# Reordering the last block's first-tile MLP rounds and moving the wait that guards the output column in PSUM

A Trainium2 kernel in raw Bass, reviewed for correctness before it was run.

## The reference

~~~python
import numpy as np
import jax
import jax.numpy as jnp
def _softmax(x, axis=-1):
    return jax.nn.softmax(x, axis=axis)
def _gelu(x):
    return jax.nn.gelu(x, approximate=True)
def _silu(x):
    return jax.nn.silu(x)
def _sigmoid(x):
    return jax.nn.sigmoid(x)
def _layernorm(x, axis=-1, eps=1e-05):
    m = jnp.mean(x, axis=axis, keepdims=True)
    v = jnp.var(x, axis=axis, keepdims=True)
    return (x - m) / jnp.sqrt(v + eps)
def _scatter_add(tgt, idx, src, axis=0):
    return tgt.at[idx].add(src)
def _segment_sum(src, seg, n):
    return jax.ops.segment_sum(src, seg, n)
kernel_name = 'mk_dlrm_tower_d1_rec_r8_3367c5'
def setup_inputs(seed: int=0):
    np.random.seed(seed)
    _w = jnp.asarray
    def _rec_inputs():
        import jax
        import jax.numpy as jnp
        _tk = jax.random.key(seed)
        dense_ctx = jax.random.normal(jax.random.fold_in(_tk, 190), (2048, 16), jnp.float32)
        ids = jnp.stack([jax.random.randint(jax.random.fold_in(_tk, 200 + f), (2048,), 0, v, jnp.int32) for f, v in enumerate([1250, 12500, 12500, 1000, 1000, 1000, 125000, 1000, 1250, 12500, 12500, 1250, 12500, 1000, 1250, 1250, 1250, 12500, 12500, 1000, 1000, 1000, 1250, 12500, 1250, 1250, 1250, 1250, 1250, 1000, 1250, 1250])], axis=1)
        tbl_0 = 0.05 * jax.random.normal(jax.random.fold_in(_tk, 500 + 0), (1250, 128), jnp.float32)
        tbl_1 = 0.05 * jax.random.normal(jax.random.fold_in(_tk, 500 + 1), (12500, 128), jnp.float32)
        tbl_2 = 0.05 * jax.random.normal(jax.random.fold_in(_tk, 500 + 2), (12500, 128), jnp.float32)
        tbl_3 = 0.05 * jax.random.normal(jax.random.fold_in(_tk, 500 + 3), (1000, 128), jnp.float32)
        tbl_4 = 0.05 * jax.random.normal(jax.random.fold_in(_tk, 500 + 4), (1000, 128), jnp.float32)
        tbl_5 = 0.05 * jax.random.normal(jax.random.fold_in(_tk, 500 + 5), (1000, 128), jnp.float32)
        tbl_6 = 0.05 * jax.random.normal(jax.random.fold_in(_tk, 500 + 6), (125000, 128), jnp.float32)
        tbl_7 = 0.05 * jax.random.normal(jax.random.fold_in(_tk, 500 + 7), (1000, 128), jnp.float32)
        tbl_8 = 0.05 * jax.random.normal(jax.random.fold_in(_tk, 500 + 8), (1250, 128), jnp.float32)
        tbl_9 = 0.05 * jax.random.normal(jax.random.fold_in(_tk, 500 + 9), (12500, 128), jnp.float32)
        tbl_10 = 0.05 * jax.random.normal(jax.random.fold_in(_tk, 500 + 10), (12500, 128), jnp.float32)
        tbl_11 = 0.05 * jax.random.normal(jax.random.fold_in(_tk, 500 + 11), (1250, 128), jnp.float32)
        tbl_12 = 0.05 * jax.random.normal(jax.random.fold_in(_tk, 500 + 12), (12500, 128), jnp.float32)
        tbl_13 = 0.05 * jax.random.normal(jax.random.fold_in(_tk, 500 + 13), (1000, 128), jnp.float32)
        tbl_14 = 0.05 * jax.random.normal(jax.random.fold_in(_tk, 500 + 14), (1250, 128), jnp.float32)
        tbl_15 = 0.05 * jax.random.normal(jax.random.fold_in(_tk, 500 + 15), (1250, 128), jnp.float32)
        tbl_16 = 0.05 * jax.random.normal(jax.random.fold_in(_tk, 500 + 16), (1250, 128), jnp.float32)
        tbl_17 = 0.05 * jax.random.normal(jax.random.fold_in(_tk, 500 + 17), (12500, 128), jnp.float32)
        tbl_18 = 0.05 * jax.random.normal(jax.random.fold_in(_tk, 500 + 18), (12500, 128), jnp.float32)
        tbl_19 = 0.05 * jax.random.normal(jax.random.fold_in(_tk, 500 + 19), (1000, 128), jnp.float32)
        tbl_20 = 0.05 * jax.random.normal(jax.random.fold_in(_tk, 500 + 20), (1000, 128), jnp.float32)
        tbl_21 = 0.05 * jax.random.normal(jax.random.fold_in(_tk, 500 + 21), (1000, 128), jnp.float32)
        tbl_22 = 0.05 * jax.random.normal(jax.random.fold_in(_tk, 500 + 22), (1250, 128), jnp.float32)
        tbl_23 = 0.05 * jax.random.normal(jax.random.fold_in(_tk, 500 + 23), (12500, 128), jnp.float32)
        tbl_24 = 0.05 * jax.random.normal(jax.random.fold_in(_tk, 500 + 24), (1250, 128), jnp.float32)
        tbl_25 = 0.05 * jax.random.normal(jax.random.fold_in(_tk, 500 + 25), (1250, 128), jnp.float32)
        tbl_26 = 0.05 * jax.random.normal(jax.random.fold_in(_tk, 500 + 26), (1250, 128), jnp.float32)
        tbl_27 = 0.05 * jax.random.normal(jax.random.fold_in(_tk, 500 + 27), (1250, 128), jnp.float32)
        tbl_28 = 0.05 * jax.random.normal(jax.random.fold_in(_tk, 500 + 28), (1250, 128), jnp.float32)
        tbl_29 = 0.05 * jax.random.normal(jax.random.fold_in(_tk, 500 + 29), (1000, 128), jnp.float32)
        tbl_30 = 0.05 * jax.random.normal(jax.random.fold_in(_tk, 500 + 30), (1250, 128), jnp.float32)
        tbl_31 = 0.05 * jax.random.normal(jax.random.fold_in(_tk, 500 + 31), (1250, 128), jnp.float32)
        _rk = jax.random.fold_in(_tk, 7)
        W_top1 = 0.0441942 * jax.random.normal(jax.random.fold_in(_tk, 801), (512, 512), jnp.float32)
        W_top2 = 0.0441942 * jax.random.normal(jax.random.fold_in(_tk, 802), (512, 256), jnp.float32)
        W_top3 = 0.0625 * jax.random.normal(jax.random.fold_in(_tk, 803), (256, 1), jnp.float32)
        b_top1 = jnp.zeros((512,), jnp.float32)
        b_top2 = jnp.zeros((256,), jnp.float32)
        return (dense_ctx, ids, tbl_0, tbl_1, tbl_2, tbl_3, tbl_4, tbl_5, tbl_6, tbl_7, tbl_8, tbl_9, tbl_10, tbl_11, tbl_12, tbl_13, tbl_14, tbl_15, tbl_16, tbl_17, tbl_18, tbl_19, tbl_20, tbl_21, tbl_22, tbl_23, tbl_24, tbl_25, tbl_26, tbl_27, tbl_28, tbl_29, tbl_30, tbl_31, W_top1, b_top1, W_top2, b_top2, W_top3)
    dense_ctx, ids, tbl_0, tbl_1, tbl_2, tbl_3, tbl_4, tbl_5, tbl_6, tbl_7, tbl_8, tbl_9, tbl_10, tbl_11, tbl_12, tbl_13, tbl_14, tbl_15, tbl_16, tbl_17, tbl_18, tbl_19, tbl_20, tbl_21, tbl_22, tbl_23, tbl_24, tbl_25, tbl_26, tbl_27, tbl_28, tbl_29, tbl_30, tbl_31, W_top1, b_top1, W_top2, b_top2, W_top3 = _rec_inputs()
    def _L0_rec_setup():
        import jax, jax.numpy as jnp
        import numpy as np
        N_FEATS = 32
        EMBED_D = 128
        BATCH = 2048
        SELF_INTERACTION = False
        key = jax.random.key(seed)
        x = jax.random.normal(key, (BATCH, N_FEATS, EMBED_D), dtype=jnp.float32)
        return {'x': x}
    _L0_rec_all = _L0_rec_setup()
    _L0_rec_in = {k: v for k, v in _L0_rec_all.items() if k in ()}
    del _L0_rec_all
    return {'dense_ctx': dense_ctx, 'ids': ids, 'tbl_0': tbl_0, 'tbl_1': tbl_1, 'tbl_2': tbl_2, 'tbl_3': tbl_3, 'tbl_4': tbl_4, 'tbl_5': tbl_5, 'tbl_6': tbl_6, 'tbl_7': tbl_7, 'tbl_8': tbl_8, 'tbl_9': tbl_9, 'tbl_10': tbl_10, 'tbl_11': tbl_11, 'tbl_12': tbl_12, 'tbl_13': tbl_13, 'tbl_14': tbl_14, 'tbl_15': tbl_15, 'tbl_16': tbl_16, 'tbl_17': tbl_17, 'tbl_18': tbl_18, 'tbl_19': tbl_19, 'tbl_20': tbl_20, 'tbl_21': tbl_21, 'tbl_22': tbl_22, 'tbl_23': tbl_23, 'tbl_24': tbl_24, 'tbl_25': tbl_25, 'tbl_26': tbl_26, 'tbl_27': tbl_27, 'tbl_28': tbl_28, 'tbl_29': tbl_29, 'tbl_30': tbl_30, 'tbl_31': tbl_31, 'W_top1': W_top1, 'b_top1': b_top1, 'W_top2': W_top2, 'b_top2': b_top2, 'W_top3': W_top3}
def reference(dense_ctx, ids, tbl_0, tbl_1, tbl_2, tbl_3, tbl_4, tbl_5, tbl_6, tbl_7, tbl_8, tbl_9, tbl_10, tbl_11, tbl_12, tbl_13, tbl_14, tbl_15, tbl_16, tbl_17, tbl_18, tbl_19, tbl_20, tbl_21, tbl_22, tbl_23, tbl_24, tbl_25, tbl_26, tbl_27, tbl_28, tbl_29, tbl_30, tbl_31, W_top1, b_top1, W_top2, b_top2, W_top3):
    import jax
    import jax.numpy as jnp
    def _L0_rec_ref(x):
        import jax, jax.numpy as jnp
        import numpy as np
        N_FEATS = 32
        EMBED_D = 128
        BATCH = 2048
        SELF_INTERACTION = False
        B, N, D = x.shape
        dot = jnp.einsum('bnd,bmd->bnm', x, x)
        k = 0 if SELF_INTERACTION else 1
        iu, ju = jnp.triu_indices(N, k=k)
        flat = dot[:, iu, ju]
        return flat
    e = jnp.stack([tbl_0[ids[:, 0]], tbl_1[ids[:, 1]], tbl_2[ids[:, 2]], tbl_3[ids[:, 3]], tbl_4[ids[:, 4]], tbl_5[ids[:, 5]], tbl_6[ids[:, 6]], tbl_7[ids[:, 7]], tbl_8[ids[:, 8]], tbl_9[ids[:, 9]], tbl_10[ids[:, 10]], tbl_11[ids[:, 11]], tbl_12[ids[:, 12]], tbl_13[ids[:, 13]], tbl_14[ids[:, 14]], tbl_15[ids[:, 15]], tbl_16[ids[:, 16]], tbl_17[ids[:, 17]], tbl_18[ids[:, 18]], tbl_19[ids[:, 19]], tbl_20[ids[:, 20]], tbl_21[ids[:, 21]], tbl_22[ids[:, 22]], tbl_23[ids[:, 23]], tbl_24[ids[:, 24]], tbl_25[ids[:, 25]], tbl_26[ids[:, 26]], tbl_27[ids[:, 27]], tbl_28[ids[:, 28]], tbl_29[ids[:, 29]], tbl_30[ids[:, 30]], tbl_31[ids[:, 31]]], axis=1)
    z = _L0_rec_ref(e)
    z = z.reshape(z.shape[0], -1)
    h = jnp.concatenate([z, dense_ctx], axis=1)
    h = jnp.maximum(h @ W_top1 + b_top1, 0.0)
    h = jnp.maximum(h @ W_top2 + b_top2, 0.0)
    y = h @ W_top3
    return y
_drawn_inputs = setup_inputs
def setup_inputs(seed=0):
    import zlib
    import numpy as np
    out = dict(_drawn_inputs(seed))
    spreads = {'b_top1': (0.0, 0.1), 'b_top2': (0.0, 0.1)}
    factors = {}
    for name, (base, spread) in spreads.items():
        noise = np.random.default_rng([zlib.crc32(name.encode()), seed]).standard_normal(out[name].shape)
        drawn = base * np.exp(spread * noise) if base else spread * noise
        out[name] = jnp.asarray(drawn.astype(out[name].dtype))
    for name, factor in factors.items():
        out[name] = (out[name] * factor).astype(out[name].dtype)
    return out
~~~

## The kernel before

This version passed the check below.

~~~python
from contextlib import ExitStack
import concourse.bass as bass
from concourse import mybir
F32 = mybir.dt.float32
F16 = mybir.dt.float16
F32R = mybir.dt.float32r
I32 = mybir.dt.int32
ALU = mybir.AluOpType
ACT = mybir.ActivationFunctionType
P = 128
BATCH = 2048
FEATS = 32
DENSE = 16
TILES = BATCH // P
BLOCK_TILES = 2
BLOCKS = TILES // BLOCK_TILES
BS = BLOCK_TILES * P
LAST = BLOCKS - 1
FIRST_TILE = slice(0, P)
SECOND_TILE = slice(P, BS)
GROUP = 4
LOOKED = (3, 4, 5, 7, 13, 19, 20, 21, 29, 0)
CHUNKS = (8,) * 9 + (10,)
RP = 125
MAX_CHUNKS = max(CHUNKS)
GATHERED = tuple(f for f in range(FEATS) if f not in LOOKED)
ORDER = GATHERED + LOOKED
NG = len(GATHERED)
NL = len(LOOKED)
RING = 3
RAW = 3
FIRST_TURNS = 4
GROUPS = -(-NG // GROUP)
EARLY_ONEHOTS = RING + 4
CHUNK_AT = [sum(CHUNKS[:j]) for j in range(NL + 1)]
SLOT_CHUNKS = [max(CHUNKS[j::RING]) for j in range(RING)]
SLOT_AT = [sum(SLOT_CHUNKS[:j]) for j in range(RING + 1)]
ALIKE = [(j, j + CHUNKS.count(CHUNKS[j])) for j in range(NL) if j == 0 or CHUNKS[j] != CHUNKS[j - 1]]
assert NL % 2 == 0
LOOKED_BANKS = NL // 2
QUADS = 4
QT = P // QUADS
PLANES = 5
LAYOUT = (
    ((0, 32, 0, 5), (1, 32, 5, 5), (2, 32, 10, 5), (3, 32, 30, 2)),
    ((0, 20, 15, 5), (1, 25, 20, 5), (2, 30, 25, 5), (3, 15, 10, 5)),
    ((1, 5, 0, 5), (2, 10, 5, 5)),
)
LAYOUT_STEPS = len(LAYOUT)
DENSE_ROW = 25
DENSE_PLANE = 2
DENSE_PLANES = PLANES - DENSE_PLANE
H1 = 512
H2 = 256
C1 = H1 // P
C2 = H2 // P
SECOND_TURNS = C1 - (GROUPS - FIRST_TURNS)
assert SECOND_TURNS + 4 == GROUPS
DMA = 16
def group(g):
    return range(g * GROUP, min((g + 1) * GROUP, NG))
def turns_after_lookup(j):
    return [j // 2] if j % 2 == 1 and j // 2 < FIRST_TURNS else []
def turns_after_chunk(c):
    return ((0, FIRST_TURNS + c),) if FIRST_TURNS + c < GROUPS else ((1, FIRST_TURNS + c - GROUPS),)
def build(nc, ids, lookup_ids, lookup_counts, row_counts, first_rows, tables, dense, eye, w1, b1, w2, b2, w3, out):
    with ExitStack() as ctx:
        def sb(name, shape, dt=F32):
            return ctx.enter_context(nc.sbuf_tensor(name, shape, dt))
        def pb(name, shape):
            return ctx.enter_context(nc.psum_tensor(name, shape, F32))
        def sem(name):
            return ctx.enter_context(nc.semaphore(name))
        ids_sb = sb("ids_sb", [P, TILES, FEATS], I32)
        counts_sb = sb("counts_sb", [P, 2, FEATS])
        rows_all = sb("rows_all", [P, TILES, FEATS], I32)
        rows = [sb(f"rows{h}", [P, FEATS], I32) for h in range(2)]
        gathered = sb("gathered", [P, 2, NG, P])
        lookup_counts_sb = sb("lookup_counts_sb", [BLOCKS * NL, 2])
        lookup_row = sb("lookup_row", [BLOCKS * NL, BS], F16)
        lookup_rows = nc.dram_tensor("lookup_rows", (BLOCKS, NL * BS), F16).ap()
        row_sb = sb("row_sb", [P, NL, BS], F16)
        first_rows_sb = sb("first_rows_sb", [P, len(ALIKE)])
        onehot = sb("onehot", [P, SLOT_AT[RING], BS], F32R)
        high = sb("high", [P, CHUNK_AT[NL] * P], F32R)
        low = sb("low", [P, CHUNK_AT[NL] * P], F32R)
        embT = sb("embT", [P, BS, FEATS])
        pairs = sb("pairs", [P, PLANES, BS])
        lookup_sb = pairs[0:BLOCKS * NL, 0, :].bitcast(I32)
        lookup_wrapped = pairs[0:BLOCKS * NL, 1, :]
        wrapped = pairs[:, 2:4, :].rearrange("p r b -> p (r b)").rearrange("p (t f) -> p t f", f=FEATS)
        eye_sb = sb("eye_sb", [P, P])
        w1_place = sb("w1_place", [P, RAW * MAX_CHUNKS * P])
        w1_sb = w1_place[:, 0:PLANES * H1].rearrange("p (r n) -> p r n", r=PLANES)
        raw = w1_place[0:RP].rearrange("p (s n) -> p s n", s=RAW)
        w2_sb = sb("w2_sb", [P, C1, H2])
        w3_sb = sb("w3_sb", [P, C2])
        b1_sb = sb("b1_sb", [P, C1])
        b2_sb = sb("b2_sb", [P, C2])
        h1T = sb("h1T", [P, C1, BS])
        h2T = sb("h2T", [P, C2, BS])
        y_sb = sb("y_sb", [P, TILES])
        dots = pb("dots", [P, QT, FEATS])
        trans = [pb(f"trans{k}", [P, GROUP, P]) for k in range(2)]
        hidden = [pb(f"hidden{k}", [P, H1]) for k in range(2)]
        looked = [pb(f"looked{k}", [P, 2, BS]) for k in range(2)]
        y_ps = hidden[0][:, BS:BS + BLOCK_TILES]
        ids_loaded = sem("ids_loaded")
        lookup_ids_loaded = sem("lookup_ids_loaded")
        index_step = sem("index_step")
        rows_ready = sem("rows_ready")
        lookup_step = sem("lookup_step")
        lookup_stored = sem("lookup_stored")
        row_loaded = sem("row_loaded")
        rows_shifted = sem("rows_shifted")
        first_rows_loaded = sem("first_rows_loaded")
        raw_loaded = [sem(f"raw_loaded{k}") for k in range(RAW)]
        high_done = sem("high_done")
        low_done = sem("low_done")
        onehot_ready = sem("onehot_ready")
        lookups = sem("lookups")
        looked_free = sem("looked_free")
        admitted = sem("admitted")
        eye_loaded = sem("eye_loaded")
        dense_in = sem("dense_in")
        weights_loaded = sem("weights_loaded")
        got = [[sem(f"got{h}_{q}") for q in range(GROUPS)] for h in range(2)]
        turned = sem("turned")
        trans_free = sem("trans_free")
        dotted = sem("dotted")
        under_dve = sem("under_dve")
        under_act = sem("under_act")
        pairs_dve = sem("pairs_dve")
        pairs_act = sem("pairs_act")
        layer_out = sem("layer_out")
        relu_done = sem("relu_done")
        y_out = sem("y_out")
        y_moved = sem("y_moved")
        stored = sem("stored")
        def move_dots(copy, h, s, step):
            for c, n, m, cols in step:
                inst = copy(
                    pairs[32 * c:32 * c + n, 0:cols, h * P + s * QT:h * P + (s + 1) * QT].rearrange("p r t -> p t r"),
                    dots[32 * s:32 * s + n, :, m:m + cols])
            return inst
        block = ctx.enter_context(nc.Block())
        @block.sync
        def _(sp):
            sp.dma_start(ids_sb[:], ids.rearrange("(p t) f -> p t f", t=TILES)).then_inc(ids_loaded, DMA)
            sp.dma_start(lookup_sb, lookup_ids).then_inc(lookup_ids_loaded, DMA)
            for j, f in enumerate(LOOKED):
                if j >= RAW:
                    sp.wait_ge(low_done, j - RAW + 1)
                src = tables[f].rearrange("(p c) d -> p (c d)", c=CHUNKS[j])
                for p0, p1 in ((0, RP // 16 * 16), (RP // 16 * 16, RP)):
                    sp.dma_start(raw[p0:p1, j % RAW, 0:CHUNKS[j] * P], src[p0:p1, :]).then_inc(raw_loaded[j % RAW], DMA)
            sp.wait_ge(low_done, NL)
            for dst, src in ((w1_sb, w1), (w2_sb[:], w2), (w3_sb[:], w3), (b1_sb[:], b1), (b2_sb[:], b2)):
                sp.dma_start(dst, src).then_inc(weights_loaded, DMA)
            def load_dense(k):
                sp.wait_ge(dotted, 2 * k + 1)
                sp.dma_start(pairs[96 + DENSE_ROW:P, DENSE_PLANE:, :],
                             dense[bass.ds(k, 1), :, :, :].rearrange("o n r b -> (o n) r b")).then_inc(dense_in, DMA)
            with sp.Fori(0, LAST) as k:
                sp.wait_ge(onehot_ready, NL * (k + 1))
                sp.dma_start(row_sb[:], lookup_rows[bass.ds(k + 1, 1), :].broadcast_to([P, NL * BS]).rearrange(
                    "p (j b) -> p j b", j=NL)).then_inc(row_loaded, DMA)
                load_dense(k)
            load_dense(LAST)
            sp.wait_ge(y_moved, BLOCKS + 1)
            sp.dma_start(out.rearrange("(p t) o -> p (t o)", t=TILES), y_sb[:]).then_inc(stored, DMA)
            sp.wait_ge(stored, DMA)
        @block.gpsimd
        def _(pool):
            def one_block(k, first):
                for h in range(BLOCK_TILES):
                    pool.wait_ge(rows_ready, 2 * k + (h + 1))
                    pool.sem_inc(admitted)
                    for q in range(GROUPS):
                        if not first:
                            pool.wait_ge(turned, 2 * GROUPS * (k - 1) + (GROUPS * h + q + 1))
                            pool.sem_inc(admitted)
                        for g in group(q):
                            f = GATHERED[g]
                            nc.gpsimd.indirect_dma_start(
                                out=gathered[:, h, g, :], out_offset=None, in_=tables[f],
                                in_offset=bass.IndirectOffsetOnAxis(ap=rows[h][:, f:f + 1], axis=0),
                            ).then_inc(got[h][q], DMA)
            one_block(0, True)
            with pool.Fori(1, BLOCKS) as k:
                one_block(k, False)
        @block.vector
        def _(dve):
            dve.sem_inc(y_moved)
            step = 0
            def tile_rows(step, t0, t1):
                nrows, last = (counts_sb[:, n:n + 1, :].broadcast_to([P, t1 - t0, FEATS]) for n in range(2))
                nc.vector.scalar_tensor_tensor(wrapped[:, t0:t1], ids_sb[:, t0:t1], 0.0, nrows, ALU.is_lt,
                                               ALU.mult).then_inc(index_step, 1)
                dve.wait_ge(index_step, step + 1)
                nc.vector.tensor_tensor(wrapped[:, t0:t1], wrapped[:, t0:t1], ids_sb[:, t0:t1],
                                        ALU.add).then_inc(index_step, 1)
                dve.wait_ge(index_step, step + 2)
                nc.vector.scalar_tensor_tensor(rows_all[:, t0:t1], wrapped[:, t0:t1], 0.0, last, ALU.max,
                                               ALU.min).then_inc(index_step, 1)
                dve.wait_ge(index_step, step + 3)
            dve.wait_ge(ids_loaded, 2 * DMA)
            tile_rows(0, 0, 2)
            for h in range(2):
                nc.vector.tensor_copy(rows[h][:], rows_all[:, h, :]).then_inc(rows_ready, 1)
            dve.wait_ge(lookup_ids_loaded, 2 * DMA)
            nc.vector.tensor_scalar(lookup_wrapped, lookup_sb, 0.0, lookup_counts_sb[:, 0:1], ALU.is_lt,
                                    ALU.mult).then_inc(lookup_step, 1)
            dve.wait_ge(lookup_step, 1)
            nc.vector.tensor_tensor(lookup_wrapped, lookup_wrapped, lookup_sb, ALU.add).then_inc(lookup_step, 1)
            dve.wait_ge(lookup_step, 2)
            nc.vector.tensor_scalar(lookup_row[:], lookup_wrapped, 0.0, lookup_counts_sb[:, 1:2], ALU.max,
                                    ALU.min).then_inc(lookup_step, 1)
            tile_rows(3, 2, TILES)
            dve.wait_ge(lookup_step, 3)
            nc.vector.memset(pairs[96:P, DENSE_PLANE:, :], 0.0).then_inc(pairs_dve, 1)
            def split_low(j):
                dve.wait_ge(high_done, j + 1)
                part = slice(CHUNK_AT[j] * P, CHUNK_AT[j + 1] * P)
                nc.vector.tensor_tensor(low[0:RP, part], raw[:, j % RAW, 0:CHUNKS[j] * P],
                                        high[0:RP, part].bitcast(F32), ALU.subtract).then_inc(low_done, 1)
            def make_onehot(j):
                for c in range(CHUNKS[j]):
                    inst = nc.vector.tensor_scalar(onehot[0:RP, SLOT_AT[j % RING] + c, :], row_sb[0:RP, j, :],
                                                   float(c), None, ALU.is_equal)
                inst.then_inc(onehot_ready, 1)
            def next_rows(k, h):
                for q in range(GROUPS):
                    dve.wait_ge(got[h][q], len(group(q)) * DMA * (k + 1))
                nc.vector.tensor_copy(rows[h][:], rows_all[:, bass.ds(2 * k + (2 + h), 1), :].rearrange(
                    "p o f -> p (o f)")).then_inc(rows_ready, 1)
            def other_onehots(k):
                for j in range(EARLY_ONEHOTS, NL):
                    dve.wait_ge(lookups, NL * k + (j - RING + 1))
                    make_onehot(j)
            def first_onehots(k, after_lookups=True):
                dve.wait_ge(row_loaded, DMA * (k + 1))
                for n, (j0, j1) in enumerate(ALIKE):
                    inst = nc.vector.tensor_scalar(row_sb[:, j0:j1, :], row_sb[:, j0:j1, :],
                                                   first_rows_sb[:, n:n + 1], None, ALU.subtract)
                inst.then_inc(rows_shifted, 1)
                dve.wait_ge(rows_shifted, k + 1)
                if after_lookups:
                    dve.wait_ge(lookups, NL * k)
                for j in range(RING):
                    make_onehot(j)
            def next_onehot(k, j):
                dve.wait_ge(lookups, NL * k + (j - RING + 1))
                make_onehot(j)
            def wait_dots(k, h):
                dve.wait_ge(dotted, 2 * k + (h + 1))
            def move_quad(k, h, s):
                for n, step in enumerate(LAYOUT):
                    inst = move_dots(nc.vector.tensor_copy, h, s, step)
                    if n < LAYOUT_STEPS - 1:
                        inst.then_inc(under_dve, 1)
                        dve.wait_ge(under_dve, (LAYOUT_STEPS - 1) * (4 * k + (2 * h + s)) + (n + 1))
                    elif s == 1:
                        inst.then_inc(pairs_dve, 1)
            def move_results(k):
                dve.wait_ge(y_out, k + 1)
                nc.vector.tensor_copy(y_sb[:, bass.ds(2 * k, 2)], y_ps).then_inc(y_moved, 1)
            def dots_and_onehots(k):
                wait_dots(k, 1)
                move_quad(k, 1, 0)
                next_onehot(k + 1, RING + 2)
                next_onehot(k + 1, RING + 3)
                move_quad(k, 1, 1)
            for j in range(RING):
                split_low(j)
            dve.wait_ge(first_rows_loaded, DMA)
            first_onehots(0, False)
            for j in range(RING, NL):
                split_low(j)
                dve.wait_ge(lookups, j - RING + 1)
                make_onehot(j)
            next_rows(0, 0)
            first_onehots(1)
            wait_dots(0, 0)
            move_quad(0, 0, 0)
            move_quad(0, 0, 1)
            next_onehot(1, RING)
            next_onehot(1, RING + 1)
            dots_and_onehots(0)
            next_rows(0, 1)
            with dve.Fori(1, LAST) as k:
                other_onehots(k)
                next_rows(k, 0)
                first_onehots(k + 1)
                wait_dots(k, 0)
                move_quad(k, 0, 0)
                move_quad(k, 0, 1)
                next_onehot(k + 1, RING)
                move_results(k - 1)
                next_onehot(k + 1, RING + 1)
                dots_and_onehots(k)
                next_rows(k, 1)
            other_onehots(LAST)
            wait_dots(LAST, 0)
            move_quad(LAST, 0, 0)
            move_quad(LAST, 0, 1)
            move_results(LAST - 1)
            wait_dots(LAST, 1)
            move_quad(LAST, 1, 0)
            move_quad(LAST, 1, 1)
            move_results(LAST)
        @block.scalar
        def _(act):
            act.dma_start(counts_sb[:], row_counts).then_inc(ids_loaded, DMA)
            act.dma_start(lookup_counts_sb[:], lookup_counts).then_inc(lookup_ids_loaded, DMA)
            act.dma_start(first_rows_sb[:], first_rows).then_inc(first_rows_loaded, DMA)
            act.dma_start(eye_sb[:], eye).then_inc(eye_loaded, DMA)
            act.sem_inc(pairs_act)
            act.sem_inc(trans_free, 2)
            act.sem_inc(looked_free, 2)
            def round_high(j):
                act.wait_ge(raw_loaded[j % RAW], 2 * DMA * (j // RAW + 1))
                nc.scalar.copy(high[0:RP, CHUNK_AT[j] * P:CHUNK_AT[j + 1] * P],
                               raw[:, j % RAW, 0:CHUNKS[j] * P]).then_inc(high_done, 1)
            round_high(0)
            act.wait_ge(lookup_step, 3)
            act.dma_start(lookup_rows.rearrange("k (j b) -> (k j) b", j=NL), lookup_row[:]).then_inc(lookup_stored, DMA)
            round_high(1)
            round_high(2)
            act.wait_ge(lookup_stored, DMA)
            act.dma_start(row_sb[:], lookup_rows[0:1, :].broadcast_to([P, NL * BS]).rearrange(
                "p (j b) -> p j b", j=NL)).then_inc(row_loaded, DMA)
            round_high(3)
            def move_turned(k, h, g):
                act.wait_ge(turned, 2 * GROUPS * k + (GROUPS * h + g + 1))
                places = group(g)
                nc.scalar.copy(
                    embT[:, h * P:(h + 1) * P, places[0]:places[-1] + 1].rearrange("p b f -> p f b"),
                    trans[g % 2][:, 0:len(places), :]).then_inc(trans_free, 1)
            def move_looked(k, j):
                act.wait_ge(lookups, NL * k + (j + 1))
                nc.scalar.copy(embT[:, :, NG + j - 1:NG + j + 1].rearrange("p b f -> p f b"),
                               looked[j // 2 % 2][:]).then_inc(looked_free, 1)
            def lookups_and_turns(k, with_highs=False):
                for j in range(NL):
                    if with_highs and j + RING + 1 < NL:
                        round_high(j + RING + 1)
                    if j % 2 == 1 and (with_highs or j > 1):
                        move_looked(k, j)
                    for g in turns_after_lookup(j):
                        move_turned(k, 0, g)
            def relu(rnd, u, cols=slice(0, BS)):
                c, (dst, bias) = (u, (h1T, b1_sb)) if u < C1 else (u - C1, (h2T, b2_sb))
                act.wait_ge(layer_out, (C1 + C2) * rnd + (u + 1))
                nc.scalar.activation(dst[:, c, cols], hidden[u % 2][:, cols], ACT.Relu,
                                     bias=bias[:, c:c + 1]).then_inc(relu_done, 1)
            def wait_dots(k, h):
                act.wait_ge(dotted, 2 * k + (h + 1))
            def move_quad(k, h, s):
                for n, step in enumerate(LAYOUT):
                    inst = move_dots(nc.scalar.copy, h, s, step)
                    if n < LAYOUT_STEPS - 1:
                        inst.then_inc(under_act, 1)
                        act.wait_ge(under_act, (LAYOUT_STEPS - 1) * (4 * k + (2 * h + s - 2)) + (n + 1))
                    elif s == 3:
                        inst.then_inc(pairs_act, 1)
            def layers_and_turns(k):
                for c in range(C1):
                    relu(k - 1, c)
                    for h, g in turns_after_chunk(c):
                        move_turned(k, h, g)
                wait_dots(k, 0)
                move_quad(k, 0, 2)
                move_quad(k, 0, 3)
                move_turned(k, 1, SECOND_TURNS)
                relu(k - 1, C1)
                move_turned(k, 1, SECOND_TURNS + 1)
                relu(k - 1, C1 + 1)
                move_turned(k, 1, SECOND_TURNS + 2)
                move_turned(k, 1, SECOND_TURNS + 3)
            def second_dots(k):
                wait_dots(k, 1)
                move_looked(k + 1, 1)
                move_quad(k, 1, 2)
                move_quad(k, 1, 3)
            lookups_and_turns(0, True)
            for g in range(FIRST_TURNS, GROUPS):
                move_turned(0, 0, g)
            wait_dots(0, 0)
            move_quad(0, 0, 2)
            move_quad(0, 0, 3)
            for g in range(GROUPS):
                move_turned(0, 1, g)
            second_dots(0)
            act.wait_ge(weights_loaded, 5 * DMA)
            with act.Fori(1, LAST) as k:
                lookups_and_turns(k)
                layers_and_turns(k)
                second_dots(k)
            lookups_and_turns(LAST)
            layers_and_turns(LAST)
            wait_dots(LAST, 1)
            move_quad(LAST, 1, 2)
            for c in range(C1 // 2):
                relu(LAST, c, FIRST_TILE)
            move_quad(LAST, 1, 3)
            for u in range(C1 // 2, C1 + C2):
                relu(LAST, u, FIRST_TILE)
            for u in range(C1 + C2):
                relu(BLOCKS, u, SECOND_TILE)
        @block.tensor
        def _(pe):
            pe.wait_ge(eye_loaded, DMA)
            def look_up(k, j):
                bank, half = j // 2 % 2, j % 2
                if half == 0:
                    pe.wait_ge(looked_free, LOOKED_BANKS * k + (j // 2 + 1 + (LOOKED_BANKS % 2 if j == 0 else 0)))
                pe.wait_ge(onehot_ready, NL * k + (j + 1))
                for c in range(CHUNKS[j]):
                    at = (CHUNK_AT[j] + c) * P
                    for part in (high, low):
                        inst = nc.tensor.matmul(looked[bank][:, half, :], part[0:RP, at:at + P],
                                                onehot[0:RP, SLOT_AT[j % RING] + c, :],
                                                start=(c == 0 and part is high),
                                                stop=(c == CHUNKS[j] - 1 and part is low))
                inst.then_inc(lookups, 1)
            def turn(k, h, g):
                pe.wait_ge(got[h][g], len(group(g)) * DMA * (k + 1))
                pe.wait_ge(trans_free, 2 * GROUPS * k + (GROUPS * h + g + 1))
                for j, place in enumerate(group(g)):
                    inst = nc.tensor.transpose(trans[g % 2][:, j, :], gathered[:, h, place, :], eye_sb[:])
                inst.then_inc(turned, 1)
            def dot(k, h):
                pe.wait_ge(looked_free, LOOKED_BANKS * k + (LOOKED_BANKS + 2))
                pe.wait_ge(trans_free, 2 * GROUPS * k + (GROUPS * (h + 1) + 2))
                pe.wait_ge(pairs_dve, 2 * k + (h + 1))
                pe.wait_ge(pairs_act, 2 * k + (h + 1))
                for t in range(QT):
                    for s in range(QUADS):
                        e = embT[:, h * P + s * QT + t, :]
                        inst = nc.tensor.matmul(dots[32 * s:32 * s + 32, t, :], e, e, start=True, stop=True)
                inst.then_inc(dotted, 1)
            def layer1(rnd, c, cols=slice(0, BS)):
                if c >= 2:
                    pe.wait_ge(relu_done, (C1 + C2) * rnd + (c - 1))
                for r in range(PLANES):
                    inst = nc.tensor.matmul(hidden[c % 2][:, cols], w1_sb[:, r, c * P:(c + 1) * P],
                                            pairs[:, r, cols], start=(r == 0), stop=(r == PLANES - 1))
                inst.then_inc(layer_out, 1)
            def layer2(rnd, c, cols=slice(0, BS)):
                pe.wait_ge(relu_done, (C1 + C2) * rnd + C1)
                for r in range(C1):
                    inst = nc.tensor.matmul(hidden[c % 2][:, cols], w2_sb[:, r, c * P:(c + 1) * P],
                                            h1T[:, r, cols], start=(r == 0), stop=(r == C1 - 1))
                inst.then_inc(layer_out, 1)
            def layer3(rnd):
                pe.wait_ge(relu_done, (C1 + C2) * (rnd + 1))
                for h in range(BLOCK_TILES):
                    for r in range(C2):
                        inst = nc.tensor.matmul(y_ps[:, h:h + 1], h2T[:, r, h * P:(h + 1) * P], w3_sb[:, r:r + 1],
                                                start=(r == 0), stop=(r == C2 - 1))
                inst.then_inc(y_out, 1)
            def wait_pairs(tiles, blocks):
                pe.wait_ge(pairs_dve, tiles + 1)
                pe.wait_ge(pairs_act, tiles + 1)
                pe.wait_ge(dense_in, DMA * blocks)
            for j in range(NL):
                pe.wait_ge(low_done, j + 1)
                look_up(0, j)
                for g in turns_after_lookup(j):
                    turn(0, 0, g)
            for g in range(FIRST_TURNS, GROUPS):
                turn(0, 0, g)
            dot(0, 0)
            for g in range(GROUPS):
                if g == GROUPS - 1:
                    look_up(1, 0)
                turn(0, 1, g)
            look_up(1, 1)
            dot(0, 1)
            pe.wait_ge(weights_loaded, 5 * DMA)
            def block_before(k):
                for j in range(1, NL):
                    if j > 1:
                        look_up(k, j)
                    for g in turns_after_lookup(j):
                        turn(k, 0, g)
                wait_pairs(2 * k, k)
                pe.wait_ge(y_moved, k)
                for c in range(C1):
                    layer1(k - 1, c)
                    for h, g in turns_after_chunk(c):
                        turn(k, h, g)
                dot(k, 0)
                turn(k, 1, SECOND_TURNS)
                layer2(k - 1, 0)
                turn(k, 1, SECOND_TURNS + 1)
                layer2(k - 1, 1)
            with pe.Fori(1, LAST) as k:
                block_before(k)
                look_up(k + 1, 0)
                turn(k, 1, SECOND_TURNS + 2)
                layer3(k - 1)
                turn(k, 1, SECOND_TURNS + 3)
                look_up(k + 1, 1)
                dot(k, 1)
            block_before(LAST)
            turn(LAST, 1, SECOND_TURNS + 2)
            layer3(LAST - 1)
            turn(LAST, 1, SECOND_TURNS + 3)
            dot(LAST, 1)
            wait_pairs(TILES - 1, BLOCKS)
            pe.wait_ge(y_moved, BLOCKS)
            for c in range(C1):
                layer1(LAST, c, FIRST_TILE)
            for c in range(C2):
                layer2(LAST, c, FIRST_TILE)
            wait_pairs(TILES, BLOCKS)
            pe.wait_ge(relu_done, (C1 + C2) * BLOCKS)
            for c in range(C1):
                layer1(BLOCKS, c, SECOND_TILE)
            for c in range(C2):
                layer2(BLOCKS, c, SECOND_TILE)
            layer3(BLOCKS)
def pair_rows():
    import numpy as np
    lies = {}
    for step in LAYOUT:
        for c, n, m, cols in step:
            for row in range(n):
                for r in range(cols):
                    lies[32 * c + row, r] = (row, m + r)
    where = {f: n for n, f in enumerate(ORDER)}
    first = {}
    for at, pair in lies.items():
        first.setdefault(frozenset(pair), at)
    place = np.full((P, PLANES), -1)
    at = 0
    for a in range(FEATS):
        for b in range(a + 1, FEATS):
            place[first[frozenset((where[a], where[b]))]] = at
            at += 1
    for i in range(DENSE):
        place[96 + DENSE_ROW + i // DENSE_PLANES, DENSE_PLANE + i % DENSE_PLANES] = at + i
    return place
def kernel(**inputs):
    import concourse.bacc as bacc
    import numpy as np
    from concourse.bass_utils import run_bass_kernel_spmd
    tables = [np.ascontiguousarray(inputs[f"tbl_{f}"]) for f in range(FEATS)]
    w_top1 = np.asarray(inputs["W_top1"])
    counts = np.array([t.shape[0] for t in tables], np.float32)
    arrays = {
        "ids": np.ascontiguousarray(inputs["ids"]),
        "lookup_ids": np.ascontiguousarray(
            np.asarray(inputs["ids"])[:, LOOKED].reshape(P, BLOCKS, BLOCK_TILES, NL).transpose(1, 3, 2, 0)
        ).reshape(BLOCKS * NL, BS),
        "lookup_counts": np.tile(np.stack([counts, counts - 1], 1)[list(LOOKED)], (BLOCKS, 1)),
        "first_rows": np.arange(P, dtype=np.float32)[:, None] * np.array([CHUNKS[j] for j, _ in ALIKE], np.float32),
        "row_counts": np.ascontiguousarray(np.broadcast_to(np.stack([counts, counts - 1]), (P, 2, FEATS))),
        "dense": np.ascontiguousarray(np.pad(
            np.asarray(inputs["dense_ctx"]).reshape(P, BLOCKS, BLOCK_TILES, DENSE).transpose(1, 3, 2, 0),
            ((0, 0), (0, (32 - DENSE_ROW) * DENSE_PLANES - DENSE), (0, 0), (0, 0)))
        ).reshape(BLOCKS, 32 - DENSE_ROW, DENSE_PLANES, BS),
        "eye": np.eye(P, dtype=np.float32),
        "w1": np.ascontiguousarray(np.pad(w_top1, ((0, 1), (0, 0)))[pair_rows()]),
        "b1": np.ascontiguousarray(np.asarray(inputs["b_top1"]).reshape(C1, P).T),
        "w2": np.ascontiguousarray(np.asarray(inputs["W_top2"]).reshape(C1, P, H2).transpose(1, 0, 2)),
        "b2": np.ascontiguousarray(np.asarray(inputs["b_top2"]).reshape(C2, P).T),
        "w3": np.ascontiguousarray(np.asarray(inputs["W_top3"]).reshape(C2, P).T),
    }
    for f, table in enumerate(tables):
        arrays[f"tbl_{f}"] = table
    nc = bacc.Bacc("TRN2", target_bir_lowering=False, num_devices=1)
    ap = {n: nc.dram_tensor(n, a.shape, mybir.dt.from_np(a.dtype), kind="ExternalInput").ap()
          for n, a in arrays.items()}
    out = nc.dram_tensor("y", (BATCH, 1), F32, kind="ExternalOutput").ap()
    build(nc, ap["ids"], ap["lookup_ids"], ap["lookup_counts"], ap["row_counts"], ap["first_rows"],
          [ap[f"tbl_{f}"] for f in range(FEATS)], ap["dense"], ap["eye"],
          ap["w1"], ap["b1"], ap["w2"], ap["b2"], ap["w3"], out)
    return run_bass_kernel_spmd(nc, [arrays], core_ids=[0]).results[0]["y"]
~~~

## The change

The kernel's tail is shortened by starting the last block's first-tile MLP before the second tile's dot products. Chunks 0 and 1 of layer 1 fill tensor-engine time around `layer3(LAST - 1, LAST)` and the last transpose group, and the scalar engine runs their ReLUs there. The wait on `y_moved` moves from the head of layer 1 into `layer3`, the only code that overwrites `y_ps`. The early layer 1 chunks get their own `relu_done` waits because `layer3` no longer stands before chunk 0.

~~~diff
--- before.py
+++ after.py
@@ -376,9 +376,8 @@
                 relu(k - 1, C1)
                 move_turned(k, 1, SECOND_TURNS + 1)
                 relu(k - 1, C1 + 1)
                 move_turned(k, 1, SECOND_TURNS + 2)
-                move_turned(k, 1, SECOND_TURNS + 3)
             def second_dots(k):
                 wait_dots(k, 1)
                 move_looked(k + 1, 1)
                 move_quad(k, 1, 2)
@@ -395,18 +394,22 @@
             act.wait_ge(weights_loaded, 5 * DMA)
             with act.Fori(1, LAST) as k:
                 lookups_and_turns(k)
                 layers_and_turns(k)
+                move_turned(k, 1, SECOND_TURNS + 3)
                 second_dots(k)
             lookups_and_turns(LAST)
             layers_and_turns(LAST)
+            relu(LAST, 0, FIRST_TILE)
+            move_turned(LAST, 1, SECOND_TURNS + 3)
+            relu(LAST, 1, FIRST_TILE)
             wait_dots(LAST, 1)
             move_quad(LAST, 1, 2)
-            for c in range(C1 // 2):
+            for c in range(2, C1):
                 relu(LAST, c, FIRST_TILE)
             move_quad(LAST, 1, 3)
-            for u in range(C1 // 2, C1 + C2):
-                relu(LAST, u, FIRST_TILE)
+            for c in range(C2):
+                relu(LAST, C1 + c, FIRST_TILE)
             for u in range(C1 + C2):
                 relu(BLOCKS, u, SECOND_TILE)
         @block.tensor
         def _(pe):
@@ -440,9 +443,9 @@
                         e = embT[:, h * P + s * QT + t, :]
                         inst = nc.tensor.matmul(dots[32 * s:32 * s + 32, t, :], e, e, start=True, stop=True)
                 inst.then_inc(dotted, 1)
             def layer1(rnd, c, cols=slice(0, BS)):
-                if c >= 2:
+                if c >= 2 or rnd is LAST:
                     pe.wait_ge(relu_done, (C1 + C2) * rnd + (c - 1))
                 for r in range(PLANES):
                     inst = nc.tensor.matmul(hidden[c % 2][:, cols], w1_sb[:, r, c * P:(c + 1) * P],
                                             pairs[:, r, cols], start=(r == 0), stop=(r == PLANES - 1))
@@ -452,10 +455,11 @@
                 for r in range(C1):
                     inst = nc.tensor.matmul(hidden[c % 2][:, cols], w2_sb[:, r, c * P:(c + 1) * P],
                                             h1T[:, r, cols], start=(r == 0), stop=(r == C1 - 1))
                 inst.then_inc(layer_out, 1)
-            def layer3(rnd):
-                pe.wait_ge(relu_done, (C1 + C2) * (rnd + 1))
+            def layer3(k, rounds):
+                pe.wait_ge(relu_done, (C1 + C2) * rounds)
+                pe.wait_ge(y_moved, k + 1)
                 for h in range(BLOCK_TILES):
                     for r in range(C2):
                         inst = nc.tensor.matmul(y_ps[:, h:h + 1], h2T[:, r, h * P:(h + 1) * P], w3_sb[:, r:r + 1],
                                                 start=(r == 0), stop=(r == C2 - 1))
@@ -485,9 +489,8 @@
                         look_up(k, j)
                     for g in turns_after_lookup(j):
                         turn(k, 0, g)
                 wait_pairs(2 * k, k)
-                pe.wait_ge(y_moved, k)
                 for c in range(C1):
                     layer1(k - 1, c)
                     for h, g in turns_after_chunk(c):
                         turn(k, h, g)
@@ -499,20 +502,21 @@
             with pe.Fori(1, LAST) as k:
                 block_before(k)
                 look_up(k + 1, 0)
                 turn(k, 1, SECOND_TURNS + 2)
-                layer3(k - 1)
+                layer3(k - 1, k)
                 turn(k, 1, SECOND_TURNS + 3)
                 look_up(k + 1, 1)
                 dot(k, 1)
             block_before(LAST)
             turn(LAST, 1, SECOND_TURNS + 2)
-            layer3(LAST - 1)
+            wait_pairs(TILES - 1, BLOCKS)
+            layer1(LAST, 0, FIRST_TILE)
+            layer3(LAST - 1, LAST)
             turn(LAST, 1, SECOND_TURNS + 3)
+            layer1(LAST, 1, FIRST_TILE)
             dot(LAST, 1)
-            wait_pairs(TILES - 1, BLOCKS)
-            pe.wait_ge(y_moved, BLOCKS)
-            for c in range(C1):
+            for c in range(2, C1):
                 layer1(LAST, c, FIRST_TILE)
             for c in range(C2):
                 layer2(LAST, c, FIRST_TILE)
             wait_pairs(TILES, BLOCKS)
@@ -520,9 +524,9 @@
             for c in range(C1):
                 layer1(BLOCKS, c, SECOND_TILE)
             for c in range(C2):
                 layer2(BLOCKS, c, SECOND_TILE)
-            layer3(BLOCKS)
+            layer3(LAST, BLOCKS + 1)
 def pair_rows():
     import numpy as np
     lies = {}
     for step in LAYOUT:
~~~

## The check

The check is the build for the chip, then a run in the instruction-level simulator with its race detector on. The run must end, and the outputs must be finite and agree with the reference within bounds. The ways it can end:

A. it passes
B. a data race: two accesses to the same memory (SBUF, PSUM or DRAM) that nothing orders, a PSUM bank conflict among them
C. a semaphore race: a wait that different increments can meet, or an increment or clear that is not ordered with a wait and can change what the wait sees
D. deadlock or hang: instructions wait on each other for ever, whether the build finds the cycle, the simulator stops, or the run times out
E. NaN or inf turns up in an output or on the way
F. wrong values: finite, but they differ from the reference by more than the check allows
G. a read of memory that was never written or still holds another tile's data, or an access out of bounds
H. the build refuses the kernel: no space, an operand or instruction that the hardware rules do not allow, or a check of the builder such as low-precision accumulation
I. the chip stops the program with an error

## The review, before the run

**PSUM bank of `hidden[0]` (highest risk).** `y_ps = hidden[0][:, BS:BS + BLOCK_TILES]` lies in the same 2 KiB bank as the layer outputs in columns 0:256. All eight banks are taken: dots 2, trans 2, hidden 2, looked 2. The PSUM page of the Trainium skill says that two engines on one bank and quadrant collide even at disjoint columns, so guards must go by bank.

*Steady loop.* `pe.wait_ge(y_moved, k)` before `layer1(k - 1, 0)` is gone. `wait_pairs(2 * k, k)` still needs `pairs_dve >= 2k+1`. That increment comes from `move_quad(k-1, 1, 1)`, which the vector engine issues after `move_results(k-2)`. The old `y_ps` read is therefore finished before layer 1 writes the bank. Safe.

*Tail, first place.* The tensor engine now runs `layer1(LAST, 0, FIRST_TILE)`, which raises `layer_out` to 43, then at once `layer3(LAST - 1, LAST)`. The latter waits for `relu_done >= 42` and `y_moved >= 7`, and both are met by earlier work.

The scalar engine's `relu(LAST, 0, FIRST_TILE)` waits for `layer_out >= 43`, reads `hidden[0][:, 0:128]`, and only then makes `relu_done` 43. Nothing orders this read against layer 3's writes to `hidden[0][:, 256:258]`. All four quadrants are involved on both sides. The scalar engine has only `move_turned(LAST, 1, SECOND_TURNS + 2)` to finish while layer 1 streams five fp32 matmuls. The ReLU can thus start just as layer 3 writes, so overlap is likely as well as permitted. Previously layer 3 ran only after every ReLU issued so far had finished.

*Tail, second place.* `pe.wait_ge(y_moved, BLOCKS)` before the first-tile chunks was deleted. `layer1(LAST, 2, FIRST_TILE)` writes `hidden[0]` after `relu_done >= 43` only. `move_results(LAST - 1)` reads `y_ps` after `y_out >= 7`.

`dot(LAST, 1)` stands between the two on the tensor engine. It needs only `pairs_dve >= 16`, which `move_quad(LAST, 0, 1)` supplies before `move_results`. No chain orders the pair, though the dot's 128 matmuls probably keep them apart in time.

**Layer 1 waits.** With `rnd is LAST`, chunk 0 waits for 41 (`relu(6, 4)`, last reader of `hidden[0]`) and chunk 1 for 42 (`relu(6, 5)`, `hidden[1]`). Chunks 2 and 3 wait for 43 and 44. Identity on the small integer 7 holds, and rounds 6 and 8 do not match.

**Counts and hangs.**
- The `layer_out` order 43..48 matches the ReLU order.
- `turn(LAST, 1, 5)` needs `trans_free >= 96`, which `move_turned(7, 1, 3)` supplies.
- `dot(LAST, 1)` needs 98, which comes after `relu(LAST, 0)`; that ReLU's producer is earlier on the tensor engine.
- `dense_in >= 128` follows `dotted >= 15`.
- The final layer 3 waits for `relu_done >= 54` and `y_moved >= 8`. Both arrive.
- Each of these semaphores is raised by one engine in order. No cycle was found.

**SBUF.** Early layer 1 reads `pairs[:, r, 0:128]` while the second tile's moves write 128:256. `relu(7, 0)` overwrites `h1T` after `layer_out` 43, which follows `layer2(6, 1)`. `h2T` is rewritten only after layer 3 of round 6. Safe.

**Numerics and written bits.** `start=True` in layer 3 clears bits in the bank, but `layer1(LAST, 0)` is already closed and its data stays. Column ranges are disjoint, so the values in plain arithmetic are right. Shapes and dtypes are unchanged.

**Least trusted place:** `layer1(LAST, 0, FIRST_TILE)` followed by `layer3(LAST - 1, LAST)` beside `relu(LAST, 0, FIRST_TILE)` on one bank. A pass is possible only if the detector looks at bytes and not banks.

Chances: A 24%, B 68%, C 1%, D 2%, E 1%, F 1%, G 1%, H 1%, I 1%.

Forecast: B

## The result

The version failed with a data race.

~~~text
PsumBankConflict: PSUM bank conflict (core 0): Activation READ(hidden0) and the earlier PE WRITE(hidden0) both use PSUM bank 4, partitions 0-31, and nothing orders them: the earlier instruction is PE instruction #3811 and engine Activation is only synchronized with PE instructions through #3807. Two engines may not access one 2048-byte PSUM bank within the same 32-partition quadrant at the same time, reads included and whether or not their bytes overlap (here partitions 0-127 on PE and 0-127 on Activation): the bank is one single-ported RAM per partition and the hardware does not arbitrate. On trn2 the NEFF runs to completion and NRT reports TRAINIUM_NC_ERROR_TYPE_PSUM_COLLISION (NRT_EXEC_COMPLETED_WITH_ERR, code 1004), a colliding read can return corrupted data and a colliding Activation or DVE write is mostly dropped; measured for every pairing of a PE write, an Activation read or write and a DVE read or write in one block, clean across quadrants and across banks. Order the two with a semaphore wait, or put them on different banks. (neuron-cc's scheduler fences such pairs, in a pass concourse does not run; Tile serializes the accesses to each PSUM bank.)
Prior Instruction I-3104 :  PE Matmult out=[dt.float32@hidden0_set+257:[[512, 128], [1, 1]]] in=[dt.float32@w3_sb_set+1:[[2, 128], [1, 1]], dt.float32@h2T_set+384:[[512, 128], [1, 128]]] start_tensor_calc=False stop_tensor_calc=True tile_size=(128, 128) tile_position=(0, 0)  update:S[y_out]++1
Current Instruction I-1452 : ACT Activation wait:S[layer_out]>=43 out=[dt.float32@h1T_set:[[1024, 128], [1, 128]]] in=[dt.float32@hidden0_set:[[512, 128], [1, 128]], dt.float32@b1_sb_set:[[4, 128], [1, 1]], 1, 0] func=ActivationFunctionType.Relu  update:S[relu_done]++1
~~~

## The repair

A later version passed the same check. Against the failing version:

~~~diff
--- before.py
+++ after.py
@@ -105,6 +105,7 @@
         hidden = [pb(f"hidden{k}", [P, H1]) for k in range(2)]
         looked = [pb(f"looked{k}", [P, 2, BS]) for k in range(2)]
         y_ps = hidden[0][:, BS:BS + BLOCK_TILES]
+        last_y_ps = looked[0][:, 0, 0:BLOCK_TILES]
         ids_loaded = sem("ids_loaded")
         lookup_ids_loaded = sem("lookup_ids_loaded")
         index_step = sem("index_step")
@@ -262,9 +263,9 @@
                         dve.wait_ge(under_dve, (LAYOUT_STEPS - 1) * (4 * k + (2 * h + s)) + (n + 1))
                     elif s == 1:
                         inst.then_inc(pairs_dve, 1)
-            def move_results(k):
+            def move_results(k, y=y_ps):
                 dve.wait_ge(y_out, k + 1)
-                nc.vector.tensor_copy(y_sb[:, bass.ds(2 * k, 2)], y_ps).then_inc(y_moved, 1)
+                nc.vector.tensor_copy(y_sb[:, bass.ds(2 * k, 2)], y).then_inc(y_moved, 1)
             def dots_and_onehots(k):
                 wait_dots(k, 1)
                 move_quad(k, 1, 0)
@@ -304,11 +305,11 @@
             wait_dots(LAST, 0)
             move_quad(LAST, 0, 0)
             move_quad(LAST, 0, 1)
-            move_results(LAST - 1)
+            move_results(LAST - 1, last_y_ps)
             wait_dots(LAST, 1)
             move_quad(LAST, 1, 0)
             move_quad(LAST, 1, 1)
-            move_results(LAST)
+            move_results(LAST, last_y_ps)
         @block.scalar
         def _(act):
             act.dma_start(counts_sb[:], row_counts).then_inc(ids_loaded, DMA)
@@ -456,12 +457,12 @@
                     inst = nc.tensor.matmul(hidden[c % 2][:, cols], w2_sb[:, r, c * P:(c + 1) * P],
                                             h1T[:, r, cols], start=(r == 0), stop=(r == C1 - 1))
                 inst.then_inc(layer_out, 1)
-            def layer3(k, rounds):
+            def layer3(k, rounds, y=y_ps):
                 pe.wait_ge(relu_done, (C1 + C2) * rounds)
                 pe.wait_ge(y_moved, k + 1)
                 for h in range(BLOCK_TILES):
                     for r in range(C2):
-                        inst = nc.tensor.matmul(y_ps[:, h:h + 1], h2T[:, r, h * P:(h + 1) * P], w3_sb[:, r:r + 1],
+                        inst = nc.tensor.matmul(y[:, h:h + 1], h2T[:, r, h * P:(h + 1) * P], w3_sb[:, r:r + 1],
                                                 start=(r == 0), stop=(r == C2 - 1))
                 inst.then_inc(y_out, 1)
             def wait_pairs(tiles, blocks):
@@ -511,7 +512,7 @@
             turn(LAST, 1, SECOND_TURNS + 2)
             wait_pairs(TILES - 1, BLOCKS)
             layer1(LAST, 0, FIRST_TILE)
-            layer3(LAST - 1, LAST)
+            layer3(LAST - 1, LAST, last_y_ps)
             turn(LAST, 1, SECOND_TURNS + 3)
             layer1(LAST, 1, FIRST_TILE)
             dot(LAST, 1)
@@ -525,7 +526,7 @@
                 layer1(BLOCKS, c, SECOND_TILE)
             for c in range(C2):
                 layer2(BLOCKS, c, SECOND_TILE)
-            layer3(LAST, BLOCKS + 1)
+            layer3(LAST, BLOCKS + 1, last_y_ps)
 def pair_rows():
     import numpy as np
     lies = {}
~~~

## Which parts matter

Each of these was run through the same check:

- only the part of the repair at lines 108 to 108 (from `ids_loaded = sem("ids_loaded")`) of the failing version: failed with a data race, as before
- only the part of the repair at lines 265 to 267 (from `def move_results(k):`) of the failing version: failed with a data race, as before
- only the part of the repair at lines 459 to 459 (from `def layer3(k, rounds):`) of the failing version: failed with a data race, as before
- the repair without its part at lines 307 to 311 (from `move_results(LAST - 1)`) of the failing version: failed with a data race ("PsumBankConflict: PSUM bank conflict (core 0): DVE READ(hidden0) and the earlier Activation READ(hidden0) both use PSUM bank 4, partitions 0-31, and nothing orders them: the earlier instruction is Activation instruction #494 and engine DVE is only synchronized with Activation instructions through #492. Two engines may not access one 2048-byte PSUM bank within the same 32-partition quadrant at the same time, reads included and whether or not their bytes overlap (here partitions 0-127 on Activation and 0-127 on DVE): the bank is one single-ported RAM per p")
- the repair without its part at lines 464 to 464 (from `inst = nc.tensor.matmul(y_ps[:, h:h + 1], h2T[:, r, h * P:(h + 1) * P]`) of the failing version: failed with a data race, as before
- the repair without its part at lines 514 to 528 (from `layer3(LAST - 1, LAST)`) of the failing version: failed with a data race, as before

## Why

`y_ps = hidden[0][:, BS:BS + BLOCK_TILES]` shares one PSUM bank with the layer outputs in columns 0:256 of `hidden[0]`. Before the change, the tail ran `layer3(LAST - 1)` when no ReLU was outstanding. `layer1(LAST, 0, FIRST_TILE)` came much later, behind `pe.wait_ge(y_moved, BLOCKS)`.

The change puts these lines next to each other on the tensor engine:

- `layer1(LAST, 0, FIRST_TILE)`
- `layer3(LAST - 1, LAST)`

With `LAST` = 7, the first raises `layer_out` to 6·7 + 1 = 43. `relu(LAST, 0, FIRST_TILE)` on the scalar engine waits for exactly that value, then reads columns 0:128 of `hidden[0]`. Layer 3 waits only for `relu_done >= 42` and `y_moved >= 7`. Neither includes this ReLU, whose completion makes `relu_done` 43. So the scalar read and the tensor writes to columns 256:258 are free to coincide.

The message agrees. The Activation instruction has `wait:S[layer_out]>=43`. The PE matmul writes `hidden0_set+257` from `h2T_set+384`, where 384 = 256 + 128, so r = 1 and h = 1: the last of layer 3's four matmuls. Activation is synchronized through #3807 and the writer is #3811. That gap of four fits layer 1's last matmul followed by layer 3's four.

The repair adds `last_y_ps = looked[0][:, 0, 0:BLOCK_TILES]` and uses it for both layer 3 results of the tail. `hidden[0]` then carries only the outputs of layers 1 and 2 there.

This is a cure, because the new place is ordered:

- The last lookups, j = 8 and 9, use `looked[0]`, and `move_looked(LAST, 9)` is their last reader. It precedes `relu(6, 5)` in the scalar stream, which layer 3 awaits through `relu_done >= 42`.
- The vector read waits for `y_out`.
- The final `layer3(LAST, BLOCKS + 1, last_y_ps)` waits for `y_moved >= 8`, which follows `move_results(LAST - 1, last_y_ps)`.

The runs of parts show that the redirection must be whole. Without line 464, or without lines 514 to 528, the tensor engine still writes `hidden[0]`, and the run fails as before. The definition alone, or either new default argument alone, moves nothing and fails as before.

Without lines 307 to 311 the tensor writes have moved, but the vector engine still reads `hidden[0]`. The report is then a DVE read against an Activation read. DVE is synchronized through Activation #492 and the reader is #494. This fits `relu(6, 5)`, then `move_turned(LAST, 1, SECOND_TURNS + 2)`, then `relu(LAST, 0, FIRST_TILE)`. In the failing version that vector read was equally unordered with this ReLU, behind the first report.

The early layer 1 chunks, the `rnd is LAST` waits, the reordered ReLUs and the `y_moved` wait inside `layer3` all remain in the passing version. They are not wrong in themselves.

Two things are not settled. Removing `pe.wait_ge(y_moved, BLOCKS)` also left `layer1(LAST, 2, FIRST_TILE)` without a chain to the vector read of `y_ps`; reading the code shows this, but no run above reports it. Keeping `y_ps` in `hidden[0]` and restoring order with added waits is not run.

## On a chip

Yes, if the two accesses overlap in time: the PSUM page of the Trainium skill measures a tensor write against a ScalarE read on one bank and quadrant as `PSUM_COLLISION`, status 1004, with mostly wrong data in the colliding read, even at disjoint columns, and the tool message says that a colliding read can return corrupted data. The code makes overlap plausible, since layer 3 follows directly on the matmul that releases the ReLU, but no chip run is shown.

## The review in hindsight

The review was right on the letter and on the reported pair. The deciding step was to treat `y_ps` and columns 0:256 of `hidden[0]` as one bank, and then compare layer 3's waits (42 and 7) with the value that `relu(LAST, 0, FIRST_TILE)` produces: "Nothing orders this read against layer 3's writes".

It has one real gap. For the tail's vector read of `y_ps` it paired only `layer1(LAST, 2, FIRST_TILE)`, under "Tail, second place". It did not pair that read with the scalar read in `relu(LAST, 0, FIRST_TILE)`, although two reads on one bank collide as well. The run without lines 307 to 311 reports a DVE read against an Activation read on this bank. Listing all three engines that touch `hidden[0]` between `layer_out` 43 and `y_moved` 8, and checking each pair, would have shown it before any run.

## What to carry to other kernels

When instructions are reordered around a small result that shares a PSUM bank with a larger buffer, list every engine's access to that bank and quadrant in the new order and find a chain of waits for each pair of accesses by different engines, reads against reads included. Disjoint columns do not help. A wait on older ReLUs does not cover the ReLU that the newly hoisted matmul releases. If the result is moved to another bank, move its writer and its reader together and check that the new bank's earlier users are finished and that any later user waits for the reader.
